# Recurrent step products written twice per bank, and a finer warm-up ladder ahead of the scan on the tensor engine

A Trainium2 kernel in raw Bass, reviewed for correctness before it was run.

## The reference

~~~python
import numpy as np
import jax
import jax.numpy as jnp
def _softmax(x, axis=-1):
    return jax.nn.softmax(x, axis=axis)
def _gelu(x):
    return jax.nn.gelu(x, approximate=True)
def _silu(x):
    return jax.nn.silu(x)
def _sigmoid(x):
    return jax.nn.sigmoid(x)
def _layernorm(x, axis=-1, eps=1e-05):
    m = jnp.mean(x, axis=axis, keepdims=True)
    v = jnp.var(x, axis=axis, keepdims=True)
    return (x - m) / jnp.sqrt(v + eps)
def _scatter_add(tgt, idx, src, axis=0):
    return tgt.at[idx].add(src)
def _segment_sum(src, seg, n):
    return jax.ops.segment_sum(src, seg, n)
kernel_name = 'mk_cond_resid_d2_seqx_r4_c0d4d3'
def setup_inputs(seed: int=0):
    np.random.seed(seed)
    _w = jnp.asarray
    def _rec_inputs():
        import jax
        import jax.numpy as jnp
        _rk = jax.random.key(seed)
        x = -0.0003929 + 0.9999 * jax.random.normal(jax.random.fold_in(_rk, 1), (64, 64, 256), jnp.float32)
        _lenS = 64 - jax.random.randint(jax.random.fold_in(_rk, 7), (64,), 0, max(1, 64 // 4) + 1, jnp.int32)
        _lenS2 = 64 - jax.random.randint(jax.random.fold_in(_rk, 8), (64,), 0, max(1, 64 // 4) + 1, jnp.int32)
        cond_1024 = 0.00782532 + 1.00527 * jax.random.normal(jax.random.fold_in(_rk, 11), (64, 256), jnp.float32)
        return (x, cond_1024)
    x, cond_1024 = _rec_inputs()
    def _L0_cond_setup():
        import jax, jax.numpy as jnp
        import numpy as np
        EPS = 1e-08
        key = jax.random.key(seed)
        ks = jax.random.split(key, 8)
        B, S, D, H = (8, 512, 256, 256)
        scale = 1.0 / np.sqrt(D)
        return {'input_seq': jax.random.normal(ks[0], (B, S, D), dtype=jnp.float32), 'initial_hidden': jax.random.normal(ks[1], (B, H), dtype=jnp.float32), 'W_f': jax.random.normal(ks[2], (H, D), dtype=jnp.float32) * scale, 'b_f': jnp.zeros((H,), dtype=jnp.float32), 'W_i': jax.random.normal(ks[3], (H, D), dtype=jnp.float32) * scale, 'b_i': jnp.zeros((H,), dtype=jnp.float32), 'W_h': jax.random.normal(ks[4], (H, D), dtype=jnp.float32) * scale, 'b_h': jnp.zeros((H,), dtype=jnp.float32)}
    _L0_cond_all = _L0_cond_setup()
    _L0_cond_in = {k: v for k, v in _L0_cond_all.items() if k in ('W_f', 'b_f', 'W_i', 'b_i', 'W_h', 'b_h')}
    del _L0_cond_all
    def _L1_cond_setup():
        import jax, jax.numpy as jnp
        import numpy as np
        N, T, D, H = (128, 128, 256, 256)
        key = jax.random.key(seed)
        k1, k2, k3, k4 = jax.random.split(key, 4)
        x = jax.random.normal(k1, (N, T, D), dtype=jnp.float32)
        h0 = jax.random.normal(k2, (N, H), dtype=jnp.float32)
        Wx = jax.random.normal(k3, (D, H), dtype=jnp.float32) / np.sqrt(D)
        Wh = jax.random.normal(k4, (H, H), dtype=jnp.float32) / np.sqrt(H)
        b = jnp.zeros((H,), dtype=jnp.float32)
        return {'x': x, 'h0': h0, 'Wx': Wx, 'Wh': Wh, 'b': b}
    _L1_cond_all = _L1_cond_setup()
    _L1_cond_in = {k: v for k, v in _L1_cond_all.items() if k in ('Wx', 'Wh', 'b')}
    del _L1_cond_all
    return {'x': x, 'cond_1024': cond_1024, 'L0_cond_W_f': _L0_cond_in['W_f'], 'L0_cond_b_f': _L0_cond_in['b_f'], 'L0_cond_W_i': _L0_cond_in['W_i'], 'L0_cond_b_i': _L0_cond_in['b_i'], 'L0_cond_W_h': _L0_cond_in['W_h'], 'L0_cond_b_h': _L0_cond_in['b_h'], 'L1_cond_Wx': _L1_cond_in['Wx'], 'L1_cond_Wh': _L1_cond_in['Wh'], 'L1_cond_b': _L1_cond_in['b']}
def reference(x, cond_1024, L0_cond_W_f, L0_cond_b_f, L0_cond_W_i, L0_cond_b_i, L0_cond_W_h, L0_cond_b_h, L1_cond_Wx, L1_cond_Wh, L1_cond_b):
    import jax
    import jax.numpy as jnp
    def _L0_cond_ref(input_seq, initial_hidden, W_f, b_f, W_i, b_i, W_h, b_h):
        import jax, jax.numpy as jnp
        import numpy as np
        EPS = 1e-08
        forget_gate = jax.nn.sigmoid(jnp.einsum('bsd,hd->bsh', input_seq, W_f) + b_f)
        input_gate = jax.nn.sigmoid(jnp.einsum('bsd,hd->bsh', input_seq, W_i) + b_i)
        gate_sum = forget_gate + input_gate + EPS
        forget_norm = forget_gate / gate_sum
        input_norm = input_gate / gate_sum
        candidate = jnp.einsum('bsd,hd->bsh', input_seq, W_h) + b_h
        new_info = input_norm * candidate
        log_ret = jnp.log(forget_norm + EPS)
        log_cumprod = jnp.cumsum(log_ret, axis=1)
        B, _, H = log_cumprod.shape
        padded = jnp.concatenate([jnp.zeros((B, 1, H), dtype=log_cumprod.dtype), log_cumprod], axis=1)
        scaling = jnp.exp(log_cumprod[:, -1:, :] - padded[:, :-1, :])
        hidden = jnp.cumsum(scaling * new_info, axis=1)
        hidden = hidden + jnp.exp(log_cumprod) * initial_hidden[:, None, :]
        return hidden
    def _L1_cond_ref(x, h0, Wx, Wh, b):
        import jax, jax.numpy as jnp
        import numpy as np
        N, T, D, H = (128, 128, 256, 256)
        xp = jnp.einsum('ntd,dh->nth', x, Wx) + b
        def step(prev_h, xp_t):
            next_h = jnp.tanh(xp_t + prev_h @ Wh)
            return (next_h, next_h)
        _, h = jax.lax.scan(step, h0, jnp.swapaxes(xp, 0, 1))
        return jnp.swapaxes(h, 0, 1)
    x = x + _L0_cond_ref(x, cond_1024, L0_cond_W_f, L0_cond_b_f, L0_cond_W_i, L0_cond_b_i, L0_cond_W_h, L0_cond_b_h)
    x = x + _L1_cond_ref(x, cond_1024, L1_cond_Wx, L1_cond_Wh, L1_cond_b)
    return x
_drawn_inputs = setup_inputs
def setup_inputs(seed=0):
    import zlib
    import numpy as np
    out = dict(_drawn_inputs(seed))
    spreads = {'L0_cond_b_f': (0.0, 0.8),
     'L0_cond_b_i': (0.0, 0.8),
     'L0_cond_b_h': (0.0, 0.8),
     'L1_cond_b': (0.0, 0.1)}
    factors = {}
    for name, (base, spread) in spreads.items():
        noise = np.random.default_rng([zlib.crc32(name.encode()), seed]).standard_normal(out[name].shape)
        drawn = base * np.exp(spread * noise) if base else spread * noise
        out[name] = jnp.asarray(drawn.astype(out[name].dtype))
    for name, factor in factors.items():
        out[name] = (out[name] * factor).astype(out[name].dtype)
    return out
~~~

## The kernel before

This version passed the check below.

~~~python
from contextlib import ExitStack
import concourse.bass as bass
from concourse import mybir
F32 = mybir.dt.float32
F32R = mybir.dt.float32r
BF16 = mybir.dt.bfloat16
ALU = mybir.AluOpType
ACT = mybir.ActivationFunctionType
P = 128
B = 64
S = 64
D = 256
HALVES = D // P
T = 8
NCH = S // T
COLS = T * B
RING = 4
SUF = 3
EPS = 1e-8
WARM_UP = 9
def build(nc, x, cond, w_f, b_f, w_i, b_i, w_h, b_h, wx, wh, b_x, out):
    with ExitStack() as ctx:
        def sb(name, shape, dt=F32):
            return ctx.enter_context(nc.sbuf_tensor(name, shape, dt))
        def sem(name):
            return ctx.enter_context(nc.semaphore(name))
        x_rows = sb("x_rows", [P, 2, T // 2 * D])
        o_rows = x_rows
        d_first = x_rows[:, 0, :].rearrange("p (a c) -> p a c", a=2)
        x_hi = sb("x_hi", [P, NCH, HALVES, COLS], F32R)
        x_lo = sb("x_lo", [P, NCH, HALVES, COLS], F32R)
        r_d = sb("r_d", [P, NCH + 1, HALVES, COLS])
        q_s = sb("q_s", [P, NCH, HALVES, COLS])
        den = sb("den", [P, RING, HALVES, COLS])
        suf = sb("suf", [P, SUF, HALVES, COLS])
        h_t = sb("h_t", [P, 2, HALVES, COLS])
        w_rows = h_t[:, :, :, :].rearrange("p n a c -> p (n a c)")[:, 0:3 * HALVES * D]\
            .rearrange("p (g a d) -> p g a d", g=3, a=HALVES)
        wt_hi = sb("wt_hi", [P, 3, HALVES, D], F32R)
        wt_lo = sb("wt_lo", [P, 3, HALVES, D], F32R)
        wx_f = sb("wx_f", [P, HALVES, D])
        wx_hi = sb("wx_hi", [P, HALVES, D], F32R)
        wx_lo = sb("wx_lo", [P, HALVES, D], F32R)
        wh_f = sb("wh_f", [P, HALVES, D])
        cond_rows = sb("cond_rows", [B, D])
        bias = sb("bias", [P, 3, HALVES])
        bx_rows = sb("bx_rows", [3, D])
        bx_rest = sb("bx_rest", [3, D])
        bx_part = sb("bx_part", [3, D], BF16)
        bx_part2 = sb("bx_part2", [3, D], BF16)
        bx_3 = sb("bx_3", [3, D], BF16)
        ones = sb("ones", [3, COLS], BF16)
        ident = sb("ident", [P, P])
        eps_col = sb("eps_col", [P, 1])
        first = sb("first", [P, 1])
        ps = ctx.enter_context(nc.psum_tensor("ps", [P, 8, COLS], F32))
        XT, CAND = 4, 6
        WT, H0T, WARM = (0, 6, 7), 3, 2
        x_landed = [sem(f"x_landed{q}") for q in range(2)]
        w_landed = [sem(f"w_landed{g}") for g in range(3)]
        cond_landed = sem("cond_landed")
        wx_landed = sem("wx_landed")
        wh_landed = sem("wh_landed")
        bias_landed = sem("bias_landed")
        bx_landed = sem("bx_landed")
        zeroed = sem("zeroed")
        ident_ready = sem("ident_ready")
        wt_in_psum = sem("wt_in_psum")
        wt_hi_ready = sem("wt_hi_ready")
        wt_lo_ready = sem("wt_lo_ready")
        h0_ready = sem("h0_ready")
        bx_step = sem("bx_step")
        bx_ready = sem("bx_ready")
        xt_in_psum = sem("xt_in_psum")
        x_hi_ready = sem("x_hi_ready")
        x_lo_ready = sem("x_lo_ready")
        gate_in_psum = sem("gate_in_psum")
        gate_ready = sem("gate_ready")
        den_ready = sem("den_ready")
        ln_ready = sem("ln_ready")
        inv_ready = sem("inv_ready")
        u_ready = sem("u_ready")
        u_first_ready = sem("u_first_ready")
        r_ready = sem("r_ready")
        r_last_ready = sem("r_last_ready")
        ones_ready = sem("ones_ready")
        suf_steps = sem("suf_steps")
        i_inv_ready = sem("i_inv_ready")
        i_inv_second_ready = sem("i_inv_second_ready")
        q_ready = sem("q_ready")
        q_last_ready = sem("q_last_ready")
        cand_in_psum = sem("cand_in_psum")
        w_ready = [sem(f"w_ready{a}") for a in range(HALVES)]
        w_first_ready = sem("w_first_ready")
        w_second_ready = sem("w_second_ready")
        cand_moved = sem("cand_moved")
        w_moved_ready = sem("w_moved_ready")
        s_steps = sem("s_steps")
        d_steps = sem("d_steps")
        x_sum_ready = sem("x_sum_ready")
        xd_ready = sem("xd_ready")
        x1_ready = sem("x1_ready")
        x1_hi_ready = sem("x1_hi_ready")
        x1_lo_ready = sem("x1_lo_ready")
        z_in_psum = sem("z_in_psum")
        h_ready = sem("h_ready")
        o_ready = sem("o_ready")
        o_in_psum = sem("o_in_psum")
        o_rows_ready = sem("o_rows_ready")
        o_last_ready = sem("o_last_ready")
        o_last_in_psum = sem("o_last_in_psum")
        o_last_rows_ready = sem("o_last_rows_ready")
        o_stored = [sem(f"o_stored{q}") for q in range(2)]
        def chunk_rows(tensor, c):
            return tensor[:, c * T:(c + 1) * T, :].rearrange("b (j k) d -> j b (k d)", j=2)
        def cols(t, n=1):
            return slice(t * B, (t + n) * B)
        def half_cols(th):
            return cols(th * T // 2, T // 2)
        def d_of(c):
            return d_first if c == 0 else r_d[:, c + 1]
        def last_out_psum(k):
            at = k % 2 * D if k < 2 else 0
            return ps[:, 4 * (NCH % 2) + (2, 2, 3, 0)[k], at:at + D]
        def chunk_of(n):
            return NCH - 1 - n
        CAND_ORDER = [7, 6, 5, 0, 4, 3, 1, 2]
        CAND_BANK = [CAND, CAND, CAND, XT, 0, 2, CAND, 0]
        EARLY_AFTER = {2: 0, 4: 1, 6: 2}
        EARLY = len(EARLY_AFTER)
        def split_after(c):
            if c == 0:
                return {1: (0, 1), 5: (1, 0), 6: (1, 1)}
            if c == 1:
                return {4: (2, 0), 5: (2, 1)}
            if c == 2:
                return {0: (3, 0), 1: (3, 1), 6: (4, 0), 7: (4, 1)}
            return {5: (c + 2, 0), 6: (c + 2, 1)} if c + 2 < NCH else {}
        OUT_STEPS = [(), (5, 6), (2, 3), (4, 5)]
        TRANSPOSES = [[0] * 16,
                      [0] * 9 + [2] * 4 + [0] * 3,
                      [0] * 3 + [2] * 4 + [0] * 9,
                      [0] * 7 + [2] * 4 + [0] * 5]
        PIECES = [[0] * 16,
                  [0] * 13 + [9, 6, 9],
                  [0] * 7 + [3] * 6 + [2] * 3,
                  [0] + [2] * 6 + [0] * 4 + [3, 2, 3, 2, 2]]
        MOVED = {4: x_rows[:, 1, :].rearrange("p (a c) -> p a c", a=2), 3: h_t[:, 1], 2: den[:, RING - 1]}
        MOVED_ORDER = [4, 3, 2]
        USED_ORDER = [3, 2, 4]
        block = ctx.enter_context(nc.Block())
        @block.sync
        def _(sp):
            def load_x(n):
                for j in range(2):
                    sp.dma_start(x_rows[j * B:(j + 1) * B, n % 2, :], chunk_rows(x, chunk_of(n))[j])\
                        .then_inc(x_landed[n % 2], 16)
            load_x(0)
            for g, w in enumerate((w_f, w_i)):
                sp.dma_start(w_rows[:, g, :, :], w.rearrange("(a p) d -> p a d", p=P)).then_inc(w_landed[g], 16)
            load_x(1)
            sp.dma_start(w_rows[:, 2, :, :], w_h.rearrange("(a p) d -> p a d", p=P)).then_inc(w_landed[2], 16)
            sp.dma_start(cond_rows[:, :], cond).then_inc(cond_landed, 16)
            sp.dma_start(wx_f[:, :, :], wx.rearrange("(a p) d -> p a d", p=P)).then_inc(wx_landed, 16)
            sp.dma_start(wh_f[:, :, :], wh.rearrange("(a p) d -> p a d", p=P)).then_inc(wh_landed, 16)
            for n in range(2, NCH):
                sp.wait_ge(xt_in_psum, n - 1)
                load_x(n)
            for c in range(NCH - 1):
                sp.wait_ge(o_rows_ready, 2 * c + 2)
                for j in range(2):
                    sp.dma_start(chunk_rows(out, c)[j], o_rows[j * B:(j + 1) * B, c % 2, :])\
                        .then_inc(o_stored[c % 2], 16)
            sp.wait_ge(o_rows_ready, 2 * NCH - 1)
            for k, part in ((1, slice(0, 3 * D)), (2, slice(3 * D, 4 * D))):
                sp.wait_ge(o_last_rows_ready, k)
                for j in range(2):
                    sp.dma_start(chunk_rows(out, NCH - 1)[j][:, part],
                                 o_rows[j * B:(j + 1) * B, (NCH - 1) % 2, part]).then_inc(o_stored[1], 16)
            sp.wait_ge(o_stored[0], 32 * (NCH // 2))
            sp.wait_ge(o_stored[1], 32 * (NCH // 2 + 1))
        @block.gpsimd
        def _(pool):
            nc.gpsimd.memset(ident[:, :], 0.0).then_inc(zeroed, 1)
            pool.wait_ge(zeroed, 1)
            nc.gpsimd.affine_select(out=ident[:, :], in_=ident[:, :], compare_op=ALU.not_equal, fill=1.0,
                                    base=0, pattern=[[-1, P]], channel_multiplier=1).then_inc(ident_ready, 1)
            def i_by_den(n):
                pool.wait_ge(inv_ready, n + 1)
                nc.gpsimd.tensor_tensor(q_s[:, chunk_of(n)], q_s[:, chunk_of(n)], den[:, n % RING], ALU.mult)\
                    .then_inc(i_inv_ready, 1)
            def q_chunk(n):
                pool.wait_ge(i_inv_ready, n + 1)
                pool.wait_ge(suf_steps, HALVES * T * (n + 1))
                nc.gpsimd.tensor_tensor(q_s[:, chunk_of(n)], q_s[:, chunk_of(n)], suf[:, n % SUF], ALU.mult)\
                    .then_inc(q_ready, 1)
            def x_sum(c):
                pool.wait_ge(x_lo_ready, NCH)
                if c >= RING:
                    pool.wait_ge(o_ready, 2 * (c - RING) + 2)
                else:
                    if c < 2:
                        pool.wait_ge(i_inv_ready, NCH - RING + c + 1)
                    elif c == 2:
                        pool.wait_ge(i_inv_second_ready, 1)
                    else:
                        pool.wait_ge(i_inv_ready, NCH - 1)
                    if c < RING - 1:
                        pool.wait_ge(u_ready, NCH - RING + c + 1)
                    else:
                        pool.wait_ge(u_first_ready, 1)
                if c == RING - 1:
                    pool.wait_ge(w_moved_ready, USED_ORDER.index(2) + 1)
                nc.gpsimd.tensor_tensor(den[:, c % RING], x_hi[:, c].bitcast(F32), x_lo[:, c].bitcast(F32),
                                        ALU.add).then_inc(x_sum_ready, 1)
            def d_half(c, th):
                for t in range(th * T // 2, (th + 1) * T // 2):
                    if c or t:
                        pool.wait_ge(d_steps, T * c + t)
                    before = d_of(c)[:, :, cols(t - 1)] if t else d_of(c - 1)[:, :, cols(T - 1)]
                    nc.gpsimd.tensor_tensor(d_of(c)[:, :, cols(t)], d_of(c)[:, :, cols(t)], before, ALU.mult)\
                        .then_inc(d_steps, 1)
                pool.wait_ge(x_sum_ready, c + 1)
                pool.wait_ge(d_steps, T * c + (th + 1) * T // 2)
                nc.gpsimd.tensor_tensor(den[:, c % RING, :, half_cols(th)], den[:, c % RING, :, half_cols(th)],
                                        d_of(c)[:, :, half_cols(th)], ALU.add).then_inc(xd_ready, 1)
            def plus_eps(n):
                c = chunk_of(n)
                pool.wait_ge(suf_steps, HALVES * T * (n + 1))
                nc.gpsimd.tensor_scalar(r_d[:, c + 1], r_d[:, c + 1], 1.0, EPS, ALU.mult, ALU.add).then_inc(r_ready, 1)
            i_by_den(0)
            for n in range(NCH - 3):
                i_by_den(n + 1)
                q_chunk(n)
                plus_eps(n)
            x_sum(0)
            pool.wait_ge(inv_ready, NCH)
            nc.gpsimd.tensor_tensor(r_d[:, 1], r_d[:, 1], den[:, (NCH - 1) % RING], ALU.mult).then_inc(u_first_ready, 1)
            i_by_den(NCH - 1)
            pool.wait_ge(r_last_ready, 1)
            pool.wait_ge(h0_ready, 2)
            d_half(0, 0)
            d_half(0, 1)
            x_sum(1)
            pool.wait_ge(r_last_ready, 3)
            d_half(1, 0)
            d_half(1, 1)
            pool.wait_ge(r_ready, NCH - 3)
            for c in range(2, NCH):
                x_sum(c)
                d_half(c, 0)
                d_half(c, 1)
        @block.scalar
        def _(act):
            act.wait_ge(ones_ready, 1)
            nc.scalar.activation(first[:, :], first[:, :], ACT.Sigmoid)
            with nc.allow_non_contiguous_dma(reason="bias vectors of 1 KB"):
                for g, b in enumerate((b_f, b_i, b_h)):
                    act.dma_start(bias[:, g, :], b.rearrange("(a p) -> p a", p=P)).then_inc(bias_landed, 16)
            for j in range(3):
                act.dma_start(bx_rows[j:j + 1, :], b_x.rearrange("(a n) -> a n", a=1)).then_inc(bx_landed, 16)
            def split_x(n):
                act.wait_ge(xt_in_psum, n + 1)
                nc.scalar.activation(x_hi[:, chunk_of(n)], ps[:, XT:XT + 2], ACT.Copy).then_inc(x_hi_ready, 1)
            def split_w(g):
                act.wait_ge(wt_in_psum, g + 1)
                nc.scalar.activation(wt_hi[:, g], ps[:, WT[g]].rearrange("p (a h) -> p a h", a=HALVES), ACT.Copy)\
                    .then_inc(wt_hi_ready, 1)
            def sigmoids(n):
                c = chunk_of(n)
                for g in range(2):
                    for a in range(HALVES):
                        act.wait_ge(gate_in_psum, 4 * n + 2 * g + a + 1)
                        to = (r_d[:, c + 1, a], q_s[:, c, a])[g]
                        nc.scalar.activation(to, ps[:, 2 * g + a], ACT.Sigmoid, bias=bias[:, g, a:a + 1])\
                            .then_inc(gate_ready, 1)
            def inverses(n):
                nc.scalar.preload_act_table_set("natural_log_exp_and_others")
                for k in range(n, n + 2):
                    act.wait_ge(den_ready, k + 1)
                    nc.scalar.activation(den[:, k % RING], den[:, k % RING], ACT.Ln).then_inc(ln_ready, 1)
                    if k == n and n + 3 < NCH:
                        split_x(n + 3)
                for k in range(n, n + 2):
                    act.wait_ge(ln_ready, k + 1)
                    nc.scalar.activation(den[:, k % RING], den[:, k % RING], ACT.Exp, scale=-1.0)\
                        .then_inc(inv_ready, 1)
            split_w(0)
            split_x(0)
            split_w(1)
            split_w(2)
            act.wait_ge(wt_in_psum, 4)
            for a in range(HALVES):
                nc.scalar.activation(r_d[:, 0, a, cols(T - 1)], ps[:, H0T, cols(a)], ACT.Copy).then_inc(h0_ready, 1)
            act.wait_ge(wx_landed, 16)
            nc.scalar.activation(wx_hi[:, :, :], wx_f[:, :, :], ACT.Copy).then_inc(wt_hi_ready, 1)
            act.wait_ge(bias_landed, 48)
            split_x(1)
            for n in range(0, NCH, 2):
                sigmoids(n)
                if n + 2 < NCH:
                    split_x(n + 2)
                sigmoids(n + 1)
                inverses(n)
            def tanh(c, t):
                if c >= 2 and t == 0:
                    act.wait_ge(o_ready, 2 * (c - 1))
                if c == 1 and t == 0:
                    act.wait_ge(w_moved_ready, USED_ORDER.index(3) + 1)
                for a in range(HALVES):
                    act.wait_ge(z_in_psum, HALVES * (T * c + t) + a + 1)
                    nc.scalar.activation(h_t[:, c % 2, a, cols(t)],
                                         ps[:, 4 * (c % 2) + 2 * a + t % 2, cols(t // 2)], ACT.Tanh)\
                        .then_inc(h_ready, 1)
            def split_x1(c, th):
                act.wait_ge(x1_ready, 2 * c + th + 1)
                nc.scalar.activation(x_hi[:, c, :, half_cols(th)], den[:, c % RING, :, half_cols(th)], ACT.Copy)\
                    .then_inc(x1_hi_ready, 1)
            def out_rows(c, part):
                act.wait_ge(o_in_psum, T // 2 * c + 2 * part + 2)
                if c == 1 and part == 0:
                    act.wait_ge(w_moved_ready, USED_ORDER.index(4) + 1)
                if c >= 2 and part == 0:
                    act.wait_ge(o_stored[c % 2], 32 * (c // 2))
                nc.scalar.activation(o_rows[:, c % 2, 2 * part * D:2 * (part + 1) * D],
                                     ps[:, 4 * (c % 2) + part], ACT.Copy).then_inc(o_rows_ready, 1)
            def move_candidate(c):
                for a in range(HALVES):
                    m = CAND_ORDER.index(c)
                    act.wait_ge(cand_in_psum, 2 * m + a + 1)
                    nc.scalar.activation(MOVED[c][:, a], ps[:, CAND_BANK[m] + a], ACT.Identity,
                                         bias=bias[:, 2, a:a + 1]).then_inc(cand_moved, 1)
            def plus_eps(c):
                if c:
                    act.wait_ge(suf_steps, HALVES * T * (NCH - c))
                else:
                    act.wait_ge(u_first_ready, 1)
                nc.scalar.activation(d_of(c), r_d[:, c + 1], ACT.Identity, bias=eps_col[:, 0:1])\
                    .then_inc(r_last_ready, 1)
            nc.scalar.preload_act_table_set("sigmoid_and_others")
            act.wait_ge(xt_in_psum, NCH)
            move_candidate(4)
            move_candidate(3)
            plus_eps(0)
            plus_eps(2)
            plus_eps(1)
            act.wait_ge(i_inv_ready, NCH - 1)
            act.wait_ge(u_first_ready, 1)
            move_candidate(2)
            split_x1(0, 0)
            for c in range(NCH):
                for t in range(T):
                    tanh(c, t)
                    if t in split_after(c):
                        split_x1(*split_after(c)[t])
                    if t in OUT_STEPS[min(c, 3)]:
                        out_rows(c - 1, OUT_STEPS[min(c, 3)].index(t))
            act.wait_ge(o_last_in_psum, 2)
            act.wait_ge(o_stored[(NCH - 1) % 2], 32 * ((NCH - 1) // 2))
            nc.scalar.activation(o_rows[:, (NCH - 1) % 2, 0:2 * D].rearrange("p (k d) -> p k d", k=2),
                                 ps[:, 4 * (NCH % 2) + 2].rearrange("p (k d) -> p k d", k=2), ACT.Copy)\
                .then_inc(o_rows_ready, 1)
        @block.vector
        def _(dve):
            def chunk_split(n):
                dve.wait_ge(x_hi_ready, n + 1)
                c = chunk_of(n)
                nc.vector.tensor_tensor(x_lo[:, c], ps[:, XT:XT + 2], x_hi[:, c].bitcast(F32), ALU.subtract)\
                    .then_inc(x_lo_ready, 1)
            def weight_split(g):
                dve.wait_ge(wt_hi_ready, g + 1)
                nc.vector.tensor_tensor(wt_lo[:, g], ps[:, WT[g]].rearrange("p (a h) -> p a h", a=HALVES),
                                        wt_hi[:, g].bitcast(F32), ALU.subtract).then_inc(wt_lo_ready, 1)
            def denominator(n):
                c = chunk_of(n)
                dve.wait_ge(gate_ready, 4 * n + 4)
                if n >= RING:
                    dve.wait_ge(i_inv_ready, n - RING + 1)
                nc.vector.scalar_tensor_tensor(den[:, n % RING], r_d[:, c + 1], EPS, q_s[:, c], ALU.add, ALU.add)\
                    .then_inc(den_ready, 1)
            def ratio(n):
                c = chunk_of(n)
                dve.wait_ge(inv_ready, n + 1)
                nc.vector.tensor_tensor(r_d[:, c + 1], r_d[:, c + 1], den[:, n % RING], ALU.mult).then_inc(u_ready, 1)
                dve.wait_ge(u_ready, n + 1)
            def suffix(n, t):
                c = chunk_of(n)
                k = T - 1 - t
                if n >= SUF and k == 0:
                    dve.wait_ge(q_ready, n - SUF + 1)
                for a in range(HALVES):
                    if n or k:
                        dve.wait_ge(suf_steps, HALVES * (T * n + k - 1) + a + 1)
                    after = suf[:, n % SUF, a, cols(t + 1)] if t < T - 1 else suf[:, (n - 1) % SUF, a, cols(0)]
                    nc.vector.scalar_tensor_tensor(suf[:, n % SUF, a, cols(t)], r_d[:, c + 1, a, cols(t)], EPS, after,
                                                   ALU.add, ALU.mult).then_inc(suf_steps, 1)
            def weighted(m, a):
                dve.wait_ge(cand_in_psum, 2 * m + a + 1)
                c = CAND_ORDER[m]
                if c >= 2:
                    dve.wait_ge(q_ready, NCH - c)
                else:
                    dve.wait_ge(q_last_ready, 3)
                ready = w_ready[a] if c >= 2 else w_second_ready
                nc.vector.scalar_tensor_tensor(q_s[:, c, a], ps[:, CAND_BANK[m] + a], bias[:, 2, a:a + 1], q_s[:, c, a],
                                               ALU.add, ALU.mult).then_inc(ready, 1)
            def weighted_first(th):
                dve.wait_ge(q_last_ready, 1 + th)
                for a in range(HALVES):
                    dve.wait_ge(cand_in_psum, 2 * CAND_ORDER.index(0) + a + 1)
                    nc.vector.scalar_tensor_tensor(q_s[:, 0, a, half_cols(th)],
                                                   ps[:, CAND_BANK[CAND_ORDER.index(0)] + a, half_cols(th)],
                                                   bias[:, 2, a:a + 1], q_s[:, 0, a, half_cols(th)],
                                                   ALU.add, ALU.mult).then_inc(w_first_ready, 1)
            def moved_product(c):
                dve.wait_ge(cand_moved, 2 * MOVED_ORDER.index(c) + 2)
                if c == 2:
                    dve.wait_ge(q_last_ready, 4)
                else:
                    dve.wait_ge(q_ready, NCH - c)
                nc.vector.tensor_tensor(q_s[:, c], q_s[:, c], MOVED[c], ALU.mult).then_inc(w_moved_ready, 1)
                dve.wait_ge(w_moved_ready, USED_ORDER.index(c) + 1)
            def i_by_den_second():
                dve.wait_ge(inv_ready, NCH - 1)
                nc.vector.tensor_tensor(q_s[:, 1], q_s[:, 1], den[:, chunk_of(1) % RING], ALU.mult)\
                    .then_inc(i_inv_second_ready, 1)
            def q_last(c, th=None):
                at = half_cols(th) if th is not None else slice(0, COLS)
                if c == 1:
                    dve.wait_ge(i_inv_second_ready, 1)
                else:
                    dve.wait_ge(i_inv_ready, NCH - 1 if c == 0 else NCH - c)
                dve.wait_ge(suf_steps, HALVES * T * NCH)
                nc.vector.tensor_tensor(q_s[:, c, :, at], q_s[:, c, :, at], suf[:, chunk_of(c) % SUF, :, at], ALU.mult)\
                    .then_inc(q_last_ready, 1)
            def prefix(c, t):
                if c == 0 and t == 0:
                    return
                for a in range(HALVES):
                    if c or t > 1:
                        dve.wait_ge(s_steps, HALVES * (T * c + t - 2) + a + 1)
                    before = q_s[:, c, a, cols(t - 1)] if t else q_s[:, c - 1, a, cols(T - 1)]
                    now = q_s[:, c, a, cols(t)]
                    nc.vector.tensor_tensor(now, now, before, ALU.add).then_inc(s_steps, 1)
            def first_layer(c, th):
                dve.wait_ge(s_steps, HALVES * (T * c + (th + 1) * T // 2 - 1))
                dve.wait_ge(xd_ready, 2 * c + th + 1)
                nc.vector.tensor_tensor(den[:, c % RING, :, half_cols(th)], den[:, c % RING, :, half_cols(th)],
                                        q_s[:, c, :, half_cols(th)], ALU.add).then_inc(x1_ready, 1)
            def x1_rest(c, th):
                dve.wait_ge(x1_hi_ready, 2 * c + th + 1)
                nc.vector.tensor_tensor(x_lo[:, c, :, half_cols(th)], den[:, c % RING, :, half_cols(th)],
                                        x_hi[:, c, :, half_cols(th)].bitcast(F32), ALU.subtract)\
                    .then_inc(x1_lo_ready, 1)
            def out_sum(c, th):
                dve.wait_ge(h_ready, HALVES * (T * c + (th + 1) * T // 2))
                if c >= 2 and th == 0:
                    dve.wait_ge(o_in_psum, T // 2 * (c - 1))
                to = suf[:, c % 2].rearrange("p a (k j b) -> p j a k b", j=2, k=T // 2)[:, th]
                x1 = den[:, c % RING, :, half_cols(th)].rearrange("p a (k b) -> p a k b", b=B)
                h = h_t[:, c % 2, :, half_cols(th)].rearrange("p a (k b) -> p a k b", b=B)
                nc.vector.tensor_tensor(to, x1, h, ALU.add).then_inc(o_ready, 1)
            def out_sum_last(k):
                c, t = NCH - 1, T // 2 + k
                dve.wait_ge(h_ready, HALVES * (T * c + t + 1))
                nc.vector.tensor_tensor(suf[:, c % 2, :, cols(2 * k + 1)], den[:, c % RING, :, cols(t)],
                                        h_t[:, c % 2, :, cols(t)], ALU.add).then_inc(o_last_ready, 1)
            nc.vector.memset(first[:, :], 0.0).then_inc(ones_ready, 1)
            nc.vector.memset(eps_col[:, :], EPS).then_inc(ones_ready, 1)
            nc.vector.memset(ones[:, :], 1.0).then_inc(ones_ready, 1)
            nc.vector.memset(suf[:, SUF - 1, :, cols(0)], 1.0).then_inc(ones_ready, 1)
            weight_split(0)
            chunk_split(0)
            weight_split(1)
            weight_split(2)
            dve.wait_ge(ones_ready, 4)
            def product(m):
                for a in range(HALVES):
                    weighted(m, a)
            def suffixes(n):
                for t in range(T - 1, -1, -1):
                    suffix(n, t)
            chunk_split(1)
            dve.wait_ge(wt_hi_ready, 4)
            nc.vector.tensor_tensor(wx_lo[:, :, :], wx_f[:, :, :], wx_hi[:, :, :].bitcast(F32), ALU.subtract)\
                .then_inc(wt_lo_ready, 1)
            steps = [0]
            def bx(ins):
                steps[0] += 1
                ins.then_inc(bx_step, 1)
                dve.wait_ge(bx_step, steps[0])
            dve.wait_ge(bx_landed, 48)
            dve.wait_ge(ident_ready, 1)
            bx(nc.vector.tensor_copy(bx_part[:, :], bx_rows[:, :]))
            bx(nc.vector.tensor_scalar(bx_3[:, :], bx_part[:, :], ident[0:3, 0:1], None, ALU.mult))
            rest = bx_rows
            for j in (1, 2):
                bx(nc.vector.tensor_tensor(bx_rest[:, :], rest[:, :], bx_part[:, :], ALU.subtract))
                bx(nc.vector.tensor_copy(bx_part[:, :], bx_rest[:, :]))
                bx(nc.vector.tensor_scalar(bx_part2[:, :], bx_part[:, :], ident[0:3, j:j + 1], None, ALU.mult))
                bx(nc.vector.tensor_tensor(bx_3[:, :], bx_3[:, :], bx_part2[:, :], ALU.add))
                rest = bx_rest
            nc.vector.tensor_copy(bx_part[:, :], bx_3[:, :]).then_inc(bx_ready, 1)
            for n in range(0, NCH, 2):
                if n:
                    ratio(n - 2)
                denominator(n)
                if n + 2 < NCH:
                    chunk_split(n + 2)
                if n:
                    suffixes(n - 2)
                if n >= 4:
                    product(n // 2 - 1)
                denominator(n + 1)
                if n + 3 < NCH:
                    chunk_split(n + 3)
                if n == 2:
                    product(0)
                if n:
                    ratio(n - 1)
                    suffixes(n - 1)
            ratio(NCH - 2)
            suffixes(NCH - 2)
            dve.wait_ge(u_first_ready, 1)
            suffixes(NCH - 1)
            for th in range(2):
                q_last(0, th)
                weighted_first(th)
                for t in range(th * T // 2, (th + 1) * T // 2):
                    if t == 1 or t == T // 2:
                        dve.wait_ge(w_first_ready, 2 * th + 2)
                    prefix(0, t)
                first_layer(0, th)
                if th == 1:
                    i_by_den_second()
                x1_rest(0, th)
            q_last(1)
            product(CAND_ORDER.index(1))
            dve.wait_ge(w_second_ready, 2)
            for t in range(T):
                prefix(1, t)
            for th in range(2):
                first_layer(1, th)
            for th in range(2):
                x1_rest(1, th)
            moved_product(3)
            q_last(2)
            moved_product(2)
            for c in range(NCH):
                if c > 1:
                    out_sum(c - 1, 1)
                if c in (1, 2):
                    for th in range(2):
                        x1_rest(c + 1, th)
                if c + 2 < NCH:
                    for t in range(T):
                        prefix(c + 2, t)
                    for th in range(2):
                        first_layer(c + 2, th)
                out_sum(c, 0)
                if c == 0:
                    out_sum(0, 1)
                    moved_product(4)
                if c >= 2 and c + 2 < NCH:
                    for th in range(2):
                        x1_rest(c + 2, th)
            for k in range(T // 2):
                out_sum_last(k)
            dve.wait_ge(o_stored[(NCH - 1) % 2], 32 * ((NCH - 1) // 2))
            for k in (2, 3):
                dve.wait_ge(o_last_in_psum, k + 1)
                nc.vector.tensor_copy(o_rows[:, (NCH - 1) % 2, k * D:(k + 1) * D], last_out_psum(k))\
                    .then_inc(o_last_rows_ready, 1)
        @block.tensor
        def _(pe):
            def transpose_w(g):
                pe.wait_ge(w_landed[g], 16)
                for dk in range(HALVES):
                    for a in range(HALVES):
                        last = nc.tensor.transpose(ps[:, WT[g], dk * D + a * P:dk * D + (a + 1) * P],
                                                   w_rows[:, g, a, dk * P:(dk + 1) * P], ident[:, :])
                last.then_inc(wt_in_psum, 1)
            def transpose_x(n):
                pe.wait_ge(x_landed[n % 2], 32 * (n // 2 + 1))
                if n:
                    pe.wait_ge(x_lo_ready, n)
                for k in range(T // 2):
                    for dk in range(HALVES):
                        to = ps[:, XT + dk].rearrange("p (j k b) -> p k j b", j=2, k=T // 2)[:, k]
                        last = nc.tensor.transpose(to, x_rows[:, n % 2, k * D + dk * P:k * D + (dk + 1) * P],
                                                   ident[:, :])
                last.then_inc(xt_in_psum, 1)
            def split_products(to, w_hi, w_lo, c, dk, a, at, start=False, stop=False):
                rows = slice(a * P, (a + 1) * P)
                for n, (w, v) in enumerate(((w_lo, x_hi), (w_hi, x_lo), (w_hi, x_hi))):
                    last = nc.tensor.matmul(to, w[:, dk, rows], at(v[:, c, dk]), start=start and n == 0,
                                            stop=stop and n == 2, skip_group_check=True)
                return last
            def all_cols(v):
                return v
            def gates(n):
                pe.wait_ge(x_hi_ready, n + 1)
                pe.wait_ge(x_lo_ready, n + 1)
                for g in range(2):
                    if n == 0:
                        pe.wait_ge(wt_lo_ready, g + 1)
                    if n == 0 and g == 1:
                        pe.wait_ge(h0_ready, 2)
                    for a in range(HALVES):
                        if n:
                            pe.wait_ge(gate_ready, 4 * (n - 1) + 2 * g + a + 1)
                        for dk in range(HALVES):
                            last = split_products(ps[:, 2 * g + a], wt_hi[:, g], wt_lo[:, g], chunk_of(n), dk, a,
                                                  all_cols, dk == 0, dk == 1)
                        last.then_inc(gate_in_psum, 1)
            def candidate(m):
                if m == 0:
                    pe.wait_ge(wt_lo_ready, 3)
                if m > EARLY:
                    pe.wait_ge(gate_ready, 4 * NCH)
                before = max((k for k in range(m) if CAND_BANK[k] == CAND_BANK[m]), default=None)
                for a in range(HALVES):
                    if before is not None:
                        if CAND_ORDER[before] in MOVED:
                            pe.wait_ge(cand_moved, 2 * MOVED_ORDER.index(CAND_ORDER[before]) + a + 1)
                        else:
                            pe.wait_ge(w_ready[a], before + 1)
                    for dk in range(HALVES):
                        last = split_products(ps[:, CAND_BANK[m] + a], wt_hi[:, 2], wt_lo[:, 2], CAND_ORDER[m], dk, a,
                                              all_cols, dk == 0, dk == 1)
                    last.then_inc(cand_in_psum, 1)
            pe.wait_ge(ident_ready, 1)
            for _ in range(WARM_UP):
                nc.tensor.matmul(ps[:, WARM, 0:P], ident[:, :], ident[:, :], start=True, stop=True,
                                 skip_group_check=True)
            transpose_w(0)
            transpose_x(0)
            transpose_w(1)
            transpose_w(2)
            pe.wait_ge(cond_landed, 16)
            for a in range(HALVES):
                last = nc.tensor.transpose(ps[:, H0T, cols(a)], cond_rows[:, a * P:(a + 1) * P], ident[0:B, 0:B])
            last.then_inc(wt_in_psum, 1)
            for n in range(NCH):
                if n + 1 < NCH:
                    transpose_x(n + 1)
                gates(n)
                if n in EARLY_AFTER:
                    candidate(EARLY_AFTER[n])
            for m in range(EARLY, NCH):
                candidate(m)
            def project_bias(c, bank, n, first=True):
                a = bank // 2
                nc.tensor.matmul(ps[:, 4 * (c % 2) + bank, n], bx_part[:, a * P:(a + 1) * P], ones[:, 0:n.stop - n.start],
                                 start=first, stop=False, skip_group_check=True)
            def project_product(c, bank, part, pair, steps):
                a, par = bank // 2, bank % 2
                w, v = ((wx_lo, x_hi), (wx_hi, x_hi), (wx_hi, x_lo))[pair]
                moving = v[:, c, part].rearrange("p (s r b) -> p r s b", r=2, b=B)[:, par, steps]
                nc.tensor.matmul(ps[:, 4 * (c % 2) + bank, steps.start * B:steps.stop * B],
                                 w[:, part, a * P:(a + 1) * P], moving, start=False, stop=False, skip_group_check=True)
            def project(c, i):
                bank, part, pair = (2, 3, 0, 1)[i // 6], i // 3 % 2, i % 3
                if i % 6 == 0:
                    project_bias(c, bank, cols(0, T // 2))
                project_product(c, bank, part, pair, slice(0, T // 2))
            def project_bank(c, bank, pairs, steps, first=True):
                if 0 in pairs:
                    project_bias(c, bank, slice(steps.start * B, steps.stop * B), first)
                for part in range(HALVES):
                    for pair in pairs:
                        project_product(c, bank, part, pair, steps)
            def step_part(c, t, dk, a):
                if c or t:
                    before = h_t[:, (c - (t == 0)) % 2, dk, cols((t - 1) % T)]
                else:
                    before = r_d[:, 0, dk, cols(T - 1)]
                return nc.tensor.matmul(ps[:, 4 * (c % 2) + 2 * a + t % 2, cols(t // 2)],
                                        wh_f[:, dk, a * P:(a + 1) * P], before, start=False, stop=dk == 1,
                                        skip_group_check=True)
            def transpose_out(c, i):
                k, a = i // HALVES, i % HALVES
                if i == 0:
                    pe.wait_ge(o_ready, 2 * c + 2)
                at = k % 2 * D + a * P
                last = nc.tensor.transpose(ps[:, 4 * (c % 2) + k // 2, at:at + P],
                                           suf[:, c % 2, a, k * P:(k + 1) * P], ident[:, :])
                if a == HALVES - 1:
                    last.then_inc(o_in_psum, 1)
            def keep_warm(bank, count, n, at=0, start=True):
                for _ in range(count):
                    nc.tensor.matmul(ps[:, bank, at:at + n], wt_hi[:, 0, 0, 0:P], x_hi[:, NCH - 1, 0, 0:n],
                                     start=start, stop=True, skip_group_check=True)
            def transpose_last(k):
                if k == 0:
                    pe.wait_ge(o_ready, 2 * (NCH - 1) + 1)
                    pe.wait_ge(o_rows_ready, 2 * (NCH - 1))
                pe.wait_ge(o_last_ready, k + 1)
                for a in range(HALVES):
                    last = nc.tensor.transpose(last_out_psum(k)[:, a * P:(a + 1) * P],
                                               suf[:, (NCH - 1) % 2, a, k * P:(k + 1) * P], ident[:, :])
                last.then_inc(o_last_in_psum, 1)
            def between(c, slot):
                if c == 0:
                    if slot in (3, 11, 13):
                        keep_warm(1 - slot // 2 % 2, 2, P, at=D, start=False)
                    if slot in (0, 1):
                        project_bank(0, 1 + 2 * slot, (0, 1, 2), first_half)
                    for bank in {5: (1,), 7: (0, 2), 9: (3,)}.get(slot, ()):
                        pe.wait_ge(x1_lo_ready, 2)
                        project_bank(0, bank, (0, 1, 2), second_half, False)
                    if slot == 15:
                        pe.wait_ge(w_first_ready, 4)
                        pe.wait_ge(w_second_ready, 2)
                        pe.wait_ge(x1_hi_ready, 4)
                        for bank in (0, 2):
                            project_bank(1, bank, (0, 1), slice(0, T // 2))
                        pe.wait_ge(x1_lo_ready, 4)
                        for bank in (0, 2):
                            project_bank(1, bank, (2,), slice(0, T // 2))
                if c == 1 and slot in (0, 1):
                    project_bank(1, 1 + 2 * slot, (0, 1, 2), slice(0, T // 2))
                kind = min(c, 3)
                transposes, pieces = TRANSPOSES[kind], PIECES[kind] if c + 1 < NCH else [0] * 2 * T
                idle = not transposes[slot] and not pieces[slot] and slot % 2 and slot < 2 * T - 2
                if c > 1 and idle or c == 1 and idle and slot > 1:
                    keep_warm(4 * ((c + 1) % 2) + 3, 2, P)
                if c == NCH - 1 and slot in (14, 15):
                    transpose_last(slot - 14)
                done = sum(transposes[:slot])
                for i in range(done, done + transposes[slot]):
                    transpose_out(c - 1, i)
                done = sum(pieces[:slot])
                for i in range(done, done + pieces[slot]):
                    if i == 0:
                        pe.wait_ge(x1_lo_ready, 2 * (c + 1) + 2)
                    if i in (12, 18):
                        pe.wait_ge(o_rows_ready, 2 * (c - 1) + i // 6 - 1)
                    project(c + 1, i)
            pe.wait_ge(cand_moved, 4)
            for done, count in ((suf_steps, HALVES * T * NCH), (w_first_ready, 2), (x1_ready, 1)):
                pe.wait_ge(done, count)
                keep_warm(2, 3, COLS)
            pe.wait_ge(cand_moved, 2 * len(MOVED))
            pe.wait_ge(wt_lo_ready, 4)
            pe.wait_ge(bx_ready, 1)
            pe.wait_ge(wh_landed, 16)
            first_half, second_half = slice(0, T // 4), slice(T // 4, T // 2)
            pe.wait_ge(x1_hi_ready, 1)
            for bank in (0, 2):
                project_bank(0, bank, (0, 1), first_half)
            pe.wait_ge(x1_lo_ready, 1)
            for bank in (0, 2):
                project_bank(0, bank, (2,), first_half)
            for c in range(NCH):
                for t in range(T):
                    if c or t:
                        pe.wait_ge(h_ready, HALVES * (T * c + t) - 1)
                    step_part(c, t, 0, 0)
                    step_part(c, t, 0, 1)
                    between(c, 2 * t)
                    if c or t:
                        pe.wait_ge(h_ready, HALVES * (T * c + t))
                    step_part(c, t, 1, 0).then_inc(z_in_psum, 1)
                    step_part(c, t, 1, 1).then_inc(z_in_psum, 1)
                    between(c, 2 * t + 1)
            transpose_last(2)
            transpose_last(3)
_INS = ['x', 'cond_1024', 'L0_cond_W_f', 'L0_cond_b_f', 'L0_cond_W_i', 'L0_cond_b_i', 'L0_cond_W_h', 'L0_cond_b_h',
        'L1_cond_Wx', 'L1_cond_Wh', 'L1_cond_b']
def kernel(**inputs):
    import numpy as np
    import concourse.bacc as bacc
    from concourse.bass_utils import run_bass_kernel_spmd
    nc = bacc.Bacc("TRN2", target_bir_lowering=False, num_devices=1)
    arrays, args = {}, []
    for name in _INS:
        a = np.ascontiguousarray(inputs[name])
        arrays[f"in_{name}"] = a
        args.append(nc.dram_tensor(f"in_{name}", a.shape, mybir.dt.from_np(a.dtype), kind="ExternalInput").ap())
    out = nc.dram_tensor("out_x", (B, S, D), F32, kind="ExternalOutput").ap()
    build(nc, *args, out)
    result = run_bass_kernel_spmd(nc, [arrays], core_ids=[0])
    return result.results[0]["out_x"]
~~~

## The change

The change aims to keep the tensor engine's clock gate open through the serial tanh scan. Each recurrent product in `step_part` now streams the previous hidden state twice: once into the columns that `tanh` reads, and once into the idle upper half of the same PSUM bank. Before the scan, the three large filler bursts become many shorter ones. Each is released by a small step of the vector or scalar engine's progress, so the tensor engine has no long gap just before the recurrence.

~~~diff
--- before.py
+++ after.py
@@ -674,11 +674,12 @@
                 if c or t:
                     before = h_t[:, (c - (t == 0)) % 2, dk, cols((t - 1) % T)]
                 else:
                     before = r_d[:, 0, dk, cols(T - 1)]
-                return nc.tensor.matmul(ps[:, 4 * (c % 2) + 2 * a + t % 2, cols(t // 2)],
-                                        wh_f[:, dk, a * P:(a + 1) * P], before, start=False, stop=dk == 1,
-                                        skip_group_check=True)
+                bank = ps[:, 4 * (c % 2) + 2 * a + t % 2].rearrange("p (e n) -> p e n", e=2)
+                twice = before.unsqueeze(1).broadcast_to([P, 2, B])
+                return nc.tensor.matmul(bank[:, :, cols(t // 2)], wh_f[:, dk, a * P:(a + 1) * P], twice,
+                                        start=False, stop=dk == 1, skip_group_check=True)
             def transpose_out(c, i):
                 k, a = i // HALVES, i % HALVES
                 if i == 0:
                     pe.wait_ge(o_ready, 2 * c + 2)
@@ -737,11 +738,15 @@
                     if i in (12, 18):
                         pe.wait_ge(o_rows_ready, 2 * (c - 1) + i // 6 - 1)
                     project(c + 1, i)
             pe.wait_ge(cand_moved, 4)
-            for done, count in ((suf_steps, HALVES * T * NCH), (w_first_ready, 2), (x1_ready, 1)):
+            for k in range(T * (NCH - 2) + 1, T * NCH + 1):
+                pe.wait_ge(suf_steps, HALVES * k)
+                keep_warm(2, 2, COLS)
+            for done, count in ((q_last_ready, 1), (w_first_ready, 2), (s_steps, 2), (s_steps, 4), (x1_ready, 1),
+                                (x1_hi_ready, 1)):
                 pe.wait_ge(done, count)
-                keep_warm(2, 3, COLS)
+                keep_warm(2, 2, COLS)
             pe.wait_ge(cand_moved, 2 * len(MOVED))
             pe.wait_ge(wt_lo_ready, 4)
             pe.wait_ge(bx_ready, 1)
             pe.wait_ge(wh_landed, 16)
~~~

## The check

The check is the build for the chip, then a run in the instruction-level simulator with its race detector on. The run must end, and the outputs must be finite and agree with the reference within bounds. The ways it can end:

A. it passes
B. a data race: two accesses to the same memory (SBUF, PSUM or DRAM) that nothing orders, a PSUM bank conflict among them
C. a semaphore race: a wait that different increments can meet, or an increment or clear that is not ordered with a wait and can change what the wait sees
D. deadlock or hang: instructions wait on each other for ever, whether the build finds the cycle, the simulator stops, or the run times out
E. NaN or inf turns up in an output or on the way
F. wrong values: finite, but they differ from the reference by more than the check allows
G. a read of memory that was never written or still holds another tile's data, or an access out of bounds
H. the build refuses the kernel: no space, an operand or instruction that the hardware rules do not allow, or a check of the builder such as low-precision accumulation
I. the chip stops the program with an error

## The review, before the run

**Upper half of the scan banks (columns 256 to 511).** This is the riskiest part. `bank` is `ps[:, 4 * (c % 2) + 2 * a + t % 2]` viewed as `[P, 2, 256]`. The write covers columns `64*(t//2)` and `256 + 64*(t//2)`, 64 each. The largest column is 256+192+63 = 511, so it stays inside one bank. `tanh` still reads only `cols(t // 2)`, below 256. Other users of the upper halves:

- Candidates in banks 0 to 3 are evacuated by ACT. PE waits `cand_moved, 2 * len(MOVED)` = 6 before the first projection.
- Candidates in banks 4 to 7 are read by DVE. Slot 15 of chunk 0 waits `w_first_ready, 4` and `w_second_ready, 2` before any chunk 1 write.
- `transpose_out(c - 1)` fills banks 0 and 1 of the other set, and `out_rows` reads them whole. Before those banks are projected for chunk c+1, PE waits `o_rows_ready` at `2 * (c - 1) + i // 6 - 1`. That is 1 and 2 for c=1, and 3 and 4 for c=2, one count per part. The new upper writes come later still, in chunk c+1.
- `keep_warm(..., at=D, start=False)` in chunk 0 shares these columns, but it is PE only and its result is unread.
- The final transposes use banks 2, 3 and 0, while chunk 7 runs in banks 4 to 7.

**Bank collisions.** The set of banks each instruction touches is unchanged. Step t writes parity `t % 2` while `tanh(c, t-1)` may still read the other parity. The wait `HALVES * (T * c + t) - 1` also implies that both halves of step t-2 are finished. A bounding-interval view of the strided write reaches later steps' columns, never an unordered reader.

**Written bits.** `project_bias` with `start=True` clears the whole 2 KiB bank, as the Trainium skill's PSUM page says. The `dk=0` product then overwrites the upper half and `dk=1` adds. If `keep_warm` has set bits there, the copy accumulates finite values that nothing reads. The step uses `start=False`, so it cannot clear the projection in the lower half. Every bank has been fully written by earlier gates or candidates, so no uninitialised value is picked up.

**Warm-up waits.**
- `suf_steps` runs from 2·49 = 98 to 2·64 = 128, and DVE makes exactly 2·8·8 = 128 increments.
- `q_last_ready` 1 comes from `q_last(0, 0)`.
- `w_first_ready` 2 comes from `weighted_first(0)`.
- `s_steps` 2 and 4 come from `prefix(0, 1)` and `prefix(0, 2)`.
- `x1_ready` 1 follows `s_steps` 6.
- `x1_hi_ready` 1 comes from `split_x1(0, 0)`.

The waits stand in the order in which these events occur. Each semaphore is incremented by one engine only, so no wait can be met by competing increments.

**Deadlock.** All candidates are issued before the ladder, so DVE's `weighted` calls need nothing more from PE. ACT reaches `split_x1(0, 0)` after `move_candidate(2)`, which needs `cand_in_psum`, `i_inv_ready` and `u_first_ready`. None of these depends on the ladder. PE already waited for `x1_hi_ready` 1 shortly afterwards.

**Filler bank.** `keep_warm(2, 2, COLS)` writes bank 2 only after `cand_moved` 4, so candidate 3 has left it. It reads `x_hi[:, 7]` and `wt_hi`, which are not rewritten in that phase. ACT's read of candidate 2 is in banks 0 and 1.

**Shapes and operands.** `before` is `[P, 64]`. `unsqueeze(1).broadcast_to([P, 2, B])` gives a zero-step middle dimension that matches the `[P, 2, 64]` output. N = 128 is within 512, both operands stay fp32, and the partition dimension is untouched. The returned matmul still carries `then_inc(z_in_psum, 1)`.

**Numerics.** The lower columns receive the same contraction in the same order.

**Least trust.** The zero-step moving operand and its view helpers in `step_part` deserve the least trust. They are a new operand form for this kernel's matmuls and depend on the builder accepting them.

Chances: A 0.88, B 0.04, C 0.01, D 0.01, E 0.01, F 0.01, G 0.01, H 0.03, I 0.00

Forecast: A

## The result

The version passed the check. It also gave the right result on a Trainium2 chip.

## Which parts matter

Each of these was run through the same check:

- the change without its part at lines 678 to 680 (from `return nc.tensor.matmul(ps[:, 4 * (c % 2) + 2 * a + t % 2, cols(t // 2`) of the kernel before: passed the check
- the change without its part at lines 741 to 743 (from `for done, count in ((suf_steps, HALVES * T * NCH), (w_first_ready, 2),`) of the kernel before: passed the check

## Why

The copy in `step_part` holds because of where it lands. `bank` views one 512-column bank as two halves of 256, so step t writes `64*(t//2)` and `256 + 64*(t//2)`, 64 columns each. The largest column is 511. Each matmul stays in the bank it used before, so bank ownership does not change.

**What `tanh` reads.** It still reads `cols(t // 2)`, below 256. Those columns receive the same products in the same order, from the same weights and the same `before`.

**Readers of the upper halves.**
- In chunk 1's banks, `weighted_first(1)` reads columns 256 to 511 of banks 4 and 5. It makes the third and fourth increments of `w_first_ready`. Slot 15 of chunk 0 holds PE at `pe.wait_ge(w_first_ready, 4)` and `pe.wait_ge(w_second_ready, 2)` before it projects chunk 1.
- Candidates moved by ACT leave banks 0 to 3 before `pe.wait_ge(cand_moved, 2 * len(MOVED))`, which is 6.
- `out_rows` reads banks 0 and 1 of a set whole. Before those banks are projected again, PE waits `o_rows_ready` at `2 * (c - 1) + i // 6 - 1`: 1 and 2 when c is 1, 3 and 4 when c is 2. The new writes come after that projection on the same engine.

**Written bits.** `project_bias` starts a bank with `start=first`. The Trainium skill's page on the Partial Sum Buffer says that such a matmul clears the bits of the whole 2 KiB bank, so the copy's first product overwrites and the second adds, except where chunk 0's filler at `at=D` has set the bits first, and nothing reads the sum there. Chunk 0 is more delicate. Its banks are projected in two parts, the second by `project_bank(0, bank, (0, 1, 2), second_half, False)` after some steps have already written. That bias product does not clear. It needs the bits of columns 128 to 255 still clear. The copy starts at 256 and leaves them alone, as does the filler placed with `at=D`.

**A slip that would break it (not run).** With the copy 128 columns higher instead of 256, the copies of steps 0 to 3 would fall in columns 128 to 255. In chunk 0 most of the bits there would be set early, and the late bias product would add to a stale recurrent product. In later chunks the copy would add straight into another step's projected input. Either gives finite, wrong values.

**The ladder.** `suf_steps` is awaited at 98 up to 128, and DVE makes 2·8·8 = 128 increments. The later rungs wait for events that occur in the order listed: `q_last(0, 0)`, the two products of `weighted_first(0)`, `prefix(0, 1)`, `prefix(0, 2)`, `first_layer(0, 0)`, `split_x1(0, 0)`. All candidates stand before the ladder in PE's code, so none of these events needs PE to get past it. A rung asking for more than 128 could never be met, and PE would stop there (not run). The ladder's filler goes to bank 2 only after `pe.wait_ge(cand_moved, 4)`, when both halves of candidates 4 and 3 have been read.

**What the runs decide.** The full change passed. So did the change without the `step_part` part, and the change without the ladder part. Neither part leans on the other for correctness. No run isolates any single wait. No timing is shown, so whether the tensor engine stays warmer is not settled.

## On a chip

A simulator pass by itself would leave open how the chip treats the zero-step moving operand and the bits set by the extra columns; the chip run gave the right result, which covers both for these inputs. It does not show speed. This rests on the reported chip run and the code; the benefit of steadier activity rests on the Trainium skill's page "TensorE: Matmul & The Clock Gate" and was not measured here.

## The review in hindsight

The forecast was right. The deciding step was the column count, "The largest column is 256+192+63 = 511, so it stays inside one bank", followed by a list of other users of the upper halves, most with the wait that guards them. The ladder's counts, 98 to 128 against 128 increments, and its order of events were also worked out correctly.

There is one real gap, in the paragraph on written bits. It treats each bank as projected once with `start=True` and then used. In chunk 0 the columns 128 to 255 are projected later, by `project_bank(0, bank, (0, 1, 2), second_half, False)`, after steps have already written to the bank. That call depends on bits the new writes might have set. The answer is safe because the copies begin at column 256, which the review had already computed, but it did not apply that figure here.

The doubt about the zero-step operand was reasonable and was left to the builder; the pass closed it.

## What to carry to other kernels

When a matmul's output is widened into spare columns of a PSUM bank, list every reader and writer of that bank over the whole kernel and find what orders each one. Check the written bits as well as the data: a later product with `start=False` that is meant to overwrite needs the bits of its columns clear, so check that the widened write has not set them. For added semaphore waits, compare each value with the total increments, and check that every awaited event can happen without the waiting engine's later work.
